# A change to a kernel

A Trainium2 kernel in raw Bass. Each change is traced through the code before it is run; then its result is given, and at the end why.

## The inputs

From the reference program:

~~~python
kernel_name = 'mk_flamingo_gated_d1_seqx_r4_81bc9b'
~~~

The reference program's inputs, by name, type and shape:

~~~text
x: float32 [4, 1024, 256]
ctx_1024: float32 [4, 154, 256]
g_xattn: float32 [1]
g_ffn: float32 [1]
L0_xattn_Wq: float32 [256, 256]
L0_xattn_bq: float32 [256]
L0_xattn_Wk: float32 [256, 256]
L0_xattn_bk: float32 [256]
L0_xattn_Wv: float32 [256, 256]
L0_xattn_bv: float32 [256]
L0_xattn_Wo: float32 [256, 256]
L0_xattn_bo: float32 [256]
L0_ffn_W1: float32 [256, 1024]
L0_ffn_b1: float32 [1024]
L0_ffn_W2: float32 [1024, 256]
L0_ffn_b2: float32 [256]
~~~

## The kernel

This version passes the check below. Parts that the changes do not touch are left out, as marked.

~~~python
import concourse.bass as bass
from concourse import mybir
from contextlib import ExitStack
B, T, S, D, F = 4, 1024, 154, 256, 1024
P = 128
TILES = 4
GROUP = TILES * P
GROUPS = B * T // GROUP
PER_BATCH = T // GROUP
KD = D // P
KF = F // P
HID_RING = 4
SR = S - P
TOPK = 32
ROUNDS = TOPK // 8
STEPS = 4 * ROUNDS + 1
SCALE = float(D) ** -0.5
EPS = 1e-5
WARM_UPS = 8
TAKEN = -3.4e38
PIECES = [(0, S), (S, B * S)]
def gated_block(nc, x, x_t, w_k, w_q, ctx_t, w_vo, small, w1, w2, out):
    f32, f32r = mybir.dt.float32, mybir.dt.float32r
    ALU, ACT = mybir.AluOpType, mybir.ActivationFunctionType
    stack = ExitStack()
    with stack:
        def sb(name, shape, dt=f32):
            return stack.enter_context(nc.sbuf_tensor(name, shape, dt))
        def bank(name):
            return stack.enter_context(nc.psum_tensor(name, [P, 512], f32))
        def sem(name):
            return stack.enter_context(nc.semaphore(name))
        with ExitStack() as early:
            def sb_early(name, shape, dt=f32):
                return early.enter_context(nc.sbuf_tensor(name, shape, dt))
            wk_in = sb_early("wk_in", [P, KD, D + 1])
            wq_in = sb_early("wq_in", [P, KD, D + 1])
# ... lines 38 to 45 left out
            w1_in = sb_early("w1_in", [P, KD, F])
        x2b = sb("x2b", [P, TILES, D])
        hid = sb("hid", [P, HID_RING, GROUP])
        hid_hi = sb("hid_hi", [P, KF, GROUP], f32r)
        hid_lo = sb("hid_lo", [P, KF, GROUP], f32r)
        w2_in = sb("w2_in", [P, KF, D])
        x_all = sb("x_all", [P, GROUPS, TILES * D])
        small_in = sb("small_in", [P, 2 + KF + 2 * D])
        wk_t, bk = wk_in[:, :, 0:D], wk_in[:, :, D:D + 1]
# ... lines 55 to 105 left out
        z_ps = [bank("z_ps0"), bank("z_ps1")]
        tr_ps = [bank("tr_ps0"), bank("tr_ps1")]
        sc_ps = [bank("sc_ps0"), bank("sc_ps1")]
        y_ps = [bank("y_ps0"), bank("y_ps1")]
        last_z_ps = z_ps + sc_ps
        k_ps = [z_ps, [y_ps[1], tr_ps[1]]]
        key_ps = [tr_ps, z_ps]
        k_loaded, q_loaded, vo_loaded, small_loaded = sem("k_loaded"), sem("q_loaded"), sem("vo_loaded"), sem("small_loaded")
        ctx_loaded = [sem("ctx_first_loaded"), sem("ctx_others_loaded")]
# ... lines 115 to 126 left out
        vals_ps_made, vals_copied = sem("vals_ps_made"), sem("vals_copied")
        first_biased, others_biased = sem("first_biased"), sem("others_biased")
        vals_hi_made, vals_lo_made = sem("vals_hi_made"), sem("vals_lo_made")
        rest_moved = sem("rest_moved")
        w1_hi_made, w2_hi_made, b2_made = sem("w1_hi_made"), sem("w2_hi_made"), sem("b2_made")
        w1_lo_made, w2_lo_made = sem("w1_lo_made"), sem("w2_lo_made")
        stats1_step, norm1_step = sem("stats1_step"), sem("norm1_step")
        xt_hi_made, xt_lo_made = sem("xt_hi_made"), sem("xt_lo_made")
        first_xt_hi_made, first_xt_lo_made = sem("first_xt_hi_made"), sem("first_xt_lo_made")
        scores_made, scaled_part, scaled_made = sem("scores_made"), sem("scaled_part"), sem("scaled_made")
        topk_step, probs_made = sem("topk_step"), sem("probs_made")
        picked_made, rest_copied, inv_made = sem("picked_made"), sem("rest_copied"), sem("inv_made")
        pt_ps_made, pt_hi_made, pt_lo_made, att_made = sem("pt_ps_made"), sem("pt_hi_made"), sem("pt_lo_made"), sem("att_made")
        x2_made, stats2_step, norm2_step, x2n_made = sem("x2_made"), sem("stats2_step"), sem("norm2_step"), sem("x2n_made")
        x2nt_ps_made, x2nt_hi_made, x2nt_lo_made = sem("x2nt_ps_made"), sem("x2nt_hi_made"), sem("x2nt_lo_made")
        z_made, hid_made, hid_hi_made = sem("z_made"), sem("hid_made"), sem("hid_hi_made")
        hid_lo_made, last_lo_made = sem("hid_lo_made"), sem("last_lo_made")
        x2b_made, ffn_made, y_made, y_stored = sem("x2b_made"), sem("ffn_made"), sem("y_made"), sem("y_stored")
        vector_waited, pool_waited = sem("vector_waited"), sem("pool_waited")
        def above_zero(count):
            return not isinstance(count, int) or count > 0
        def apart(eng, waited, index):
            if not isinstance(index, int):
                eng.sem_inc(waited, 1)
        def sweep(eng, turn):
            turn(None, None, 0)
            turn(0, None, 1)
            turn(1, 0, 2)
            with eng.Fori(2, GROUPS - 1) as i:
                turn(i, i - 1, i + 1)
            turn(GROUPS - 1, GROUPS - 2, None)
            turn(None, GROUPS - 1, None)
        block = stack.enter_context(nc.Block())
        @block.sync
        def _(sp):
            def load_xt(i):
                if isinstance(i, int) and i == 1:
                    sp.wait_ge(first_xt_lo_made, 2)
                else:
                    sp.wait_ge(xt_lo_made, i - 1)
                sp.dma_start(xt_in[:], x_t[bass.ds(i, 1)].rearrange("a p k n -> p (a k) n")).then_inc(xt_loaded, 16)
            def load_x(i):
                sp.wait_ge(x_loaded, 16 * i)
                sp.dma_start(x_all[:, bass.ds(i, 1), :], x[bass.ds(i, 1)].rearrange("a p n -> p a n")).then_inc(x_loaded, 16)
            def store(i):
                for p in range(2):
                    cols = slice(2 * p * D, 2 * (p + 1) * D)
                    sp.wait_ge(y_made, 2 * i + p + 1)
                    sp.dma_start(out[bass.ds(i, 1), :, cols].rearrange("a p n -> p a n"),
                                 y[:, 2 * p:2 * p + 2, :].rearrange("p j d -> p (j d)").unsqueeze(1)).then_inc(y_stored, 16)
            sp.dma_start(wk_in[:], w_k).then_inc(k_loaded, 16)
            sp.dma_start(wq_in[:], w_q).then_inc(q_loaded, 16)
            sp.dma_start(x_all[:, 0, :], x[0]).then_inc(x_loaded, 16)
            sp.dma_start(xt_in[:], x_t[0]).then_inc(xt_loaded, 16)
            sp.dma_start(wvo_in[:], w_vo).then_inc(vo_loaded, 16)
            sp.dma_start(small_in[:], small).then_inc(small_loaded, 16)
            sp.dma_start(ctx_in[:, :, S:B * S], ctx_t[:, :, S:B * S]).then_inc(ctx_loaded[1], 16)
            sp.dma_start(w1_in[:], w1).then_inc(w1_loaded, 16)
            load_xt(1)
            sp.dma_start(w2_in[:], w2).then_inc(w2_loaded, 16)
            load_x(1)
            load_x(2)
            load_xt(2)
            sp.wait_ge(others_biased, 1)
            for b in range(1, B):
                for r in range(3):
                    sp.dma_start(stacked[32 * r:32 * (r + 1), b - 1, :], values[32 * (b - 1):32 * b, B + 1, :]).then_inc(rest_moved, 16)
            load_x(3)
            load_xt(3)
            store(0)
            with sp.Fori(4, GROUPS) as i:
                load_x(i)
                load_xt(i)
                store(i - 3)
            with sp.Fori(GROUPS - 3, GROUPS) as i:
                store(i)
            sp.wait_ge(y_stored, 2 * 16 * GROUPS)
        @block.tensor
        def _(pe):
            mm = pe.matmul
            def warm_up():
                pe.wait_ge(vector_zeroed, 1)
                for _ in range(WARM_UPS):
                    mm(y_ps[0][:, 0:P], ones[:], ones[:], start=True, stop=True)
            def project_keys(h, m):
                lo, hi = PIECES[h]
                if h == 0 and m == 0:
                    pe.wait_ge(k_loaded, 16)
                if m == 0:
                    pe.wait_ge(ctx_loaded[h], 16)
                for k in range(KD):
                    last = mm(k_ps[h][m][:, 0:hi - lo], wk_t[:, k, m * P:(m + 1) * P], ctx_in[:, k, lo:hi],
                              start=k == 0, stop=k == KD - 1)
                last.then_inc(k_proj_ps_made, 1)
            def fold_keys(h, m):
                lo, hi = PIECES[h]
                if h == 1:
                    pe.wait_ge(vals_copied, 2)
                if h == 0:
                    pe.wait_ge(wq_step, 3 * KD)
                for k in range(KD):
                    pe.wait_ge(k_proj_made, KD * h + k + 1)
                    last = mm(key_ps[h][m][:, 0:hi - lo], wq[:, k, m * P:(m + 1) * P], k_proj[:, k, lo:hi],
                              start=k == 0, stop=k == KD - 1)
                last.then_inc(keys_ps_made, 1)
            def bias_scores(h):
                lo, hi = PIECES[h]
                if h == 0:
                    pe.wait_ge(wide_made, 1)
                else:
                    pe.wait_ge(sbias_made, 1)
                for k in range(KD):
                    last = mm(y_ps[1][:, 0:hi - lo], bq_wide[:, k, :], k_proj[:, k, lo:hi], start=k == 0, stop=k == KD - 1)
                last.then_inc(sbias_ps_made, 1)
            def fold_values(m):
                pe.wait_ge(vo_loaded, 16)
                for k in range(KD):
                    last = mm(z_ps[m][:, 0:D], wv[:, k, m * P:(m + 1) * P], wo_t[:, k, :], start=k == 0, stop=k == KD - 1)
                last.then_inc(wvo_ps_made, 1)
            def fold_value_bias():
                pe.wait_ge(wide_made, 2)
                for k in range(KD):
                    last = mm(y_ps[0][:, 0:D], bv_wide[:, k, :], wo_t[:, k, :], start=k == 0, stop=k == KD - 1)
                last.then_inc(wvo_ps_made, 1)
            def values_of(n):
# ... lines 252 to 283 left out
            def transpose_picked(a, p):
                if isinstance(a, int) and a == 0 and p == 0:
                    pe.wait_ge(consts_made, 1)
                pe.wait_ge(rest_copied, 2 * a + p + 1)
                if above_zero(2 * (a - 1) + p + 1):
                    pe.wait_ge(x2nt_lo_made, 2 * (a - 1) + p + 1)
                for c in range(2):
                    for t in range(2):
                        last = pe.transpose(tr_ps[p][:, (2 * c + t) * P:(2 * c + t + 1) * P],
                                            picked[:, 2 * p + t, c * P:(c + 1) * P], ident[:])
                last.then_inc(pt_ps_made, 1)
            def attend(a, p):
                pe.wait_ge(pt_lo_made, 4 * a + 2 * p + 2)
                if p == 0:
                    pe.wait_ge(vals_lo_made, 2 if isinstance(a, int) and a < PER_BATCH else 4)
                    if above_zero(2 * (a - 1)):
                        pe.wait_ge(y_made, 2 * (a - 1))
                else:
                    pe.wait_ge(x2_made, TILES * a + 2)
                b = a // PER_BATCH
                for t in range(2):
                    dst = y_ps[0][:, t * D:(t + 1) * D]
                    rows = slice(t * P, (t + 1) * P)
                    hi, lo, rest = (v[:, bass.ds(b, 1), :].rearrange("p o d -> p (o d)") for v in (vals_hi, vals_lo, vals_rest))
                    mm(dst, pt_hi[:, 0, rows], hi, start=True, stop=False)
                    mm(dst, pt_hi[:, 0, rows], lo, start=False, stop=False)
                    mm(dst, pt_lo[:, rows], hi, start=False, stop=False)
                    last = mm(dst, pt_hi[0:96, 1, rows], rest[0:96], start=False, stop=True)
                last.then_inc(att_made, 1)
            def transpose_x2n(a, p):
                pe.wait_ge(x2n_made, TILES * a + 2 * p + 2)
                pe.wait_ge(pt_lo_made, 4 * a + 2 * p + 2)
                for k in range(KD):
                    for t in range(2):
                        last = pe.transpose(tr_ps[p][:, (2 * k + t) * P:(2 * k + t + 1) * P],
                                            x2n[:, 2 * p + t, k * P:(k + 1) * P], ident[:])
                last.then_inc(x2nt_ps_made, 1)
            def ffn_in(g, c, banks):
                if c == 0:
                    pe.wait_ge(x2nt_lo_made, 2 * g + 2)
                if above_zero(KF * g + c - len(banks) + 1):
                    pe.wait_ge(hid_made, KF * g + c - len(banks) + 1)
                dst = banks[c % len(banks)]
                cols = slice(c * P, (c + 1) * P)
                for k in range(KD):
                    mm(dst[:], w1_hi[:, k, cols], x2nt_hi[:, k, :], start=k == 0, stop=False)
                    mm(dst[:], w1_hi[:, k, cols], x2nt_lo[:, k, :], start=False, stop=False)
                    last = mm(dst[:], w1_lo[:, k, cols], x2nt_hi[:, k, :], start=False, stop=k == KD - 1)
                last.then_inc(z_made, 1)
            def ffn_out(a, g, j):
                dst = y_ps[1 - j // 2][:, (j % 2) * D:(j % 2 + 1) * D]
                rows = slice(j * P, (j + 1) * P)
                if j == 0:
                    if isinstance(g, int) and g == 0:
                        pe.wait_ge(w2_lo_made, 1)
                    if above_zero(2 * g - 1):
                        pe.wait_ge(y_made, 2 * g - 1)
                    pe.wait_ge(hid_hi_made, KF * g + KF - 1)
                if j == 2:
                    pe.wait_ge(x2_made, TILES * (g + 1 if a is None else a + 1))
                    if above_zero(2 * g):
                        pe.wait_ge(y_made, 2 * g)
                for c in range(KF):
                    if j == 0 and c == KF - 1:
                        pe.wait_ge(hid_hi_made, KF * g + KF)
                    mm(dst, hid_hi[:, c, rows], w2_hi[:, c, :], start=c == 0, stop=False)
                    mm(dst, hid_hi[:, c, rows], w2_lo[:, c, :], start=False, stop=False)
                for c in range(KF):
                    if j == 0 and c == 0:
                        pe.wait_ge(hid_lo_made, (KF - 1) * (g + 1))
                    if j == 0 and c == KF - 1:
                        pe.wait_ge(last_lo_made, g + 1)
                    last = mm(dst, hid_lo[:, c, rows], w2_hi[:, c, :], start=False, stop=c == KF - 1)
                if j % 2:
                    last.then_inc(ffn_made, 1)
            def first_turn():
                fold_values(0)
                fold_values(1)
                fold_value_bias()
                values_of(0)
                values_of(1)
                scores(0, 1)
                project_keys(1, 0)
                transpose_picked(0, 0)
                project_keys(1, 1)
                fold_keys(1, 0)
                attend(0, 0)
                fold_keys(1, 1)
                transpose_picked(0, 1)
                bias_scores(1)
                attend(0, 1)
                scores(1, 0)
                transpose_x2n(0, 0)
                values_of(2)
                values_of(3)
                values_of(4)
                transpose_x2n(0, 1)
                values_of(5)
                scores(1, 1)
                pe.wait_ge(w1_lo_made, KD)
                pe.wait_ge(sbias_made, 2)
                pe.wait_ge(other_keys_lo_made, 1)
                pe.wait_ge(vals_copied, B + 2)
            def turn(a, g, n):
                if a is None and g is None:
                    scores(n, 0)
                    return
                if g is None:
                    first_turn()
                    return
                banks = last_z_ps if a is None else z_ps
                ffn_in(g, 0, banks)
                if a is not None and above_zero(g):
                    scores(a, 1)
                ffn_in(g, 1, banks)
                ffn_in(g, 2, banks)
                if a is not None:
                    transpose_picked(a, 0)
                ffn_in(g, 3, banks)
                ffn_in(g, 4, banks)
                if a is not None:
                    attend(a, 0)
                ffn_in(g, 5, banks)
                ffn_in(g, 6, banks)
                if a is not None:
                    transpose_picked(a, 1)
                ffn_in(g, 7, banks)
                ffn_out(a, g, 0)
                if a is not None:
                    attend(a, 1)
                ffn_out(a, g, 1)
                if n is not None:
                    scores(n, 0)
                if a is not None:
                    transpose_x2n(a, 0)
                ffn_out(a, g, 2)
                if a is not None:
                    transpose_x2n(a, 1)
                ffn_out(a, g, 3)
# ... lines 423 to 431 left out
        def _(act):
            func = act.activation
            act.dma_start(ctx_in[:, :, 0:S], ctx_t[:, :, 0:S]).then_inc(ctx_loaded[0], 16)
            def copy_k(h, m):
                lo, hi = PIECES[h]
                act.wait_ge(k_proj_ps_made, KD * h + m + 1)
                func(k_proj[:, m, lo:hi], k_ps[h][m][:, 0:hi - lo], ACT.Identity, bias=bk[:, m, :]).then_inc(k_proj_made, 1)
            def first_keys_to_hi():
                for m in range(KD):
                    act.wait_ge(keys_ps_made, m + 1)
                    func(keys[:, m, 0:S], tr_ps[m][:, 0:S], ACT.Copy).then_inc(keys_hi_made, 1)
            def other_keys_to_hi(m):
                act.wait_ge(keys_ps_made, KD + m + 1)
                func(keys_f32[:, m, :], z_ps[m][:, 0:(B - 1) * S], ACT.Copy).then_inc(keys_copied, 1)
                func(keys_by_batch[:, m, 1:B, 0, :], z_ps[m][:, 0:(B - 1) * S].rearrange("p (b s) -> p b s", s=S),
                     ACT.Copy).then_inc(keys_hi_made, 1)
            def copy_score_bias(h):
                lo, hi = PIECES[h]
                act.wait_ge(sbias_ps_made, h + 1)
                func(score_bias[:, lo:hi], y_ps[1][:, 0:hi - lo], ACT.Copy).then_inc(sbias_made, 1)
            def take_tanh():
                act.wait_ge(small_loaded, 16)
                func(tanh_g[:], small_in[:, 0:2], ACT.Tanh).then_inc(tanh_made, 1)
            def fold_wvo():
                act.wait_ge(tanh_made, 1)
                for m in range(KD):
                    act.wait_ge(wvo_ps_made, m + 1)
                    func(wvo[:, m, :], z_ps[m][:, 0:D], ACT.Identity, scale=tanh_g[:, 0:1]).then_inc(wvo_made, 1)
            def scale_bv():
                act.wait_ge(wvo_ps_made, 3)
                func(vo_part[:, 0, :], y_ps[0][:, 0:D], ACT.Identity, scale=tanh_g[:, 0:1]).then_inc(bv_scaled, 1)
            def copy_values(n):
                act.wait_ge(vals_ps_made, n + 1)
                func(values[:, n, :], z_ps[n % 2][:, 0:D], ACT.Copy).then_inc(vals_copied, 1)
            def first_values_to_hi():
                act.wait_ge(first_biased, 1)
                func(vals_hi[:, 0, :], values[:, 0, :], ACT.Copy).then_inc(vals_hi_made, 1)
                func(vals_rest[:, 0, :], values[:, 1, :], ACT.Copy).then_inc(vals_hi_made, 1)
            def other_values_to_hi():
                act.wait_ge(others_biased, 1)
                func(vals_hi[:, 1:B, :], values[:, 2:B + 1, :], ACT.Copy).then_inc(vals_hi_made, 1)
                act.wait_ge(rest_moved, 16 * 3 * (B - 1))
                func(vals_rest[0:96, 1:B, :], stacked[:], ACT.Copy).then_inc(vals_hi_made, 1)
            def w1_to_hi(k):
                act.wait_ge(w1_loaded, 16)
                func(w1_hi[:, k, :], w1_in[:, k, :], ACT.Copy).then_inc(w1_hi_made, 1)
            def w2_to_hi():
                act.wait_ge(w2_loaded, 16)
                func(w2_hi[:], w2_in[:], ACT.Identity, scale=tanh_g[:, 1:2]).then_inc(w2_hi_made, 1)
            def first_xt_to_hi(p):
                act.wait_ge(xt_loaded, 16)
                rows = slice(2 * p * P, 2 * (p + 1) * P)
                func(xt_hi[:, :, rows], xt_in[:, :, rows], ACT.Copy).then_inc(first_xt_hi_made, 1)
            def xt_to_hi(n):
                act.wait_ge(xt_loaded, 16 * (n + 1))
                act.wait_ge(scores_made, 2 * n)
                func(xt_hi[:], xt_in[:], ACT.Copy).then_inc(xt_hi_made, 1)
            def exps(a, p):
                for t in range(2):
                    j = 2 * p + t
                    act.wait_ge(topk_step, (2 * a + p) * STEPS + 3)
                    func(probs[:, j, :], score[:, j, :], ACT.Exp, bias=neg_max[:, j:j + 1], scale=SCALE).then_inc(probs_made, 1)
            def pt_to_hi(a, p):
                act.wait_ge(pt_ps_made, 2 * a + p + 1)
                if above_zero(2 * a + p):
                    act.wait_ge(att_made, 2 * a + p)
                func(pt_hi[:], tr_ps[p][:].rearrange("p (k c) -> p k c", k=2), ACT.Copy).then_inc(pt_hi_made, 1)
            def x2nt_to_hi(a, p):
                act.wait_ge(x2nt_ps_made, 2 * a + p + 1)
                func(x2nt_hi[:, :, 2 * p * P:2 * (p + 1) * P], tr_ps[p][:].rearrange("p (k c) -> p k c", k=KD),
                     ACT.Copy).then_inc(x2nt_hi_made, 1)
            def relu(g, c, banks):
                act.wait_ge(z_made, KF * g + c + 1)
                if c >= HID_RING:
                    act.wait_ge(hid_lo_made, (KF - 1) * g + c - HID_RING + 1)
                elif c < HID_RING - 1 and above_zero(g):
                    act.wait_ge(hid_lo_made, (KF - 1) * (g - 1) + c + KF - HID_RING + 1)
                elif above_zero(g):
                    act.wait_ge(last_lo_made, g)
                func(hid_hi[:, c, :], banks[c % len(banks)][:], ACT.Relu, bias=b1[:, c:c + 1]).then_inc(hid_hi_made, 1)
                func(hid[:, c % HID_RING, :], banks[c % len(banks)][:], ACT.Relu, bias=b1[:, c:c + 1]).then_inc(hid_made, 1)
            def first_turn():
                copy_score_bias(0)
                take_tanh()
                fold_wvo()
                scale_bv()
                exps(0, 0)
                w1_to_hi(0)
                copy_values(0)
                copy_values(1)
                w1_to_hi(1)
                copy_k(1, 0)
                pt_to_hi(0, 0)
                first_values_to_hi()
                copy_k(1, 1)
                exps(0, 1)
                xt_to_hi(1)
                other_keys_to_hi(0)
                pt_to_hi(0, 1)
                other_keys_to_hi(1)
                copy_score_bias(1)
                w2_to_hi()
                x2nt_to_hi(0, 0)
                copy_values(2)
                copy_values(3)
                copy_values(4)
                x2nt_to_hi(0, 1)
                copy_values(5)
            def turn(a, g, n):
                if a is None and g is None:
                    copy_k(0, 0)
                    copy_k(0, 1)
                    first_xt_to_hi(0)
                    first_keys_to_hi()
                    first_xt_to_hi(1)
                    return
                if a is not None and g is None:
                    first_turn()
                    return
                if a is not None:
                    exps(a, 0)
                banks = last_z_ps if a is None else z_ps
                relu(g, 0, banks)
                if n is not None:
                    xt_to_hi(n)
                relu(g, 1, banks)
                relu(g, 2, banks)
                if a is not None:
                    pt_to_hi(a, 0)
                    exps(a, 1)
                for c in range(3, 6):
                    relu(g, c, banks)
                relu(g, 6, banks)
                if a is not None:
                    pt_to_hi(a, 1)
                relu(g, 7, banks)
                if isinstance(g, int) and g == 0:
                    other_values_to_hi()
                if a is not None:
                    x2nt_to_hi(a, 0)
                    x2nt_to_hi(a, 1)
            sweep(act, turn)
        @block.vector
        def _(dve):
            def prepare_keys():
                nc.vector.memset(ones[:], 1.0).then_inc(vector_zeroed, 1)
                dve.wait_ge(q_loaded, 16)
                for k in range(KD):
                    nc.vector.bn_stats(wq_stats[:, k, :], wq[:, k, :]).then_inc(wq_step, 1)
                for k in range(KD):
                    dve.wait_ge(wq_step, k + 1)
                    nc.vector.bn_aggr(wq_mean[:, k, :], wq_stats[:, k, :]).then_inc(wq_step, 1)
                for k in range(KD):
                    dve.wait_ge(wq_step, KD + k + 1)
                    nc.vector.tensor_scalar(wq[:, k, :], wq[:, k, :], wq_mean[:, k, 0:1], None, ALU.subtract).then_inc(wq_step, 1)
                dve.wait_ge(vector_zeroed, 1)
                for k in range(KD):
                    last = nc.vector.tensor_scalar(bq_wide[:, k, :], ones[:], bq[:, k, :], None, ALU.mult)
                last.then_inc(wide_made, 1)
            def first_keys_to_lo():
                for m in range(KD):
                    dve.wait_ge(keys_hi_made, m + 1)
                    nc.vector.tensor_tensor(keys[:, m, S:2 * S], tr_ps[m][:, 0:S], keys[:, m, 0:S], ALU.subtract).then_inc(keys_lo_made, 1)
            def widen_bv():
                dve.wait_ge(vo_loaded, 16)
                for k in range(KD):
                    last = nc.vector.tensor_scalar(bv_wide[:, k, :], ones[:], bv[:, k, :], None, ALU.mult)
                last.then_inc(wide_made, 1)
            def w2_to_lo():
                dve.wait_ge(w2_hi_made, 1)
                nc.vector.scalar_tensor_tensor(w2_lo[:], w2_in[:], tanh_g[:, 1:2], w2_hi[:], ALU.mult,
                                               ALU.subtract).then_inc(w2_lo_made, 1)
            def stats_x(n):
                dve.wait_ge(x_loaded, 16 * (n + 1))
                if above_zero(2 * n):
                    dve.wait_ge(norm1_step, 2 * n)
                apart(dve, vector_waited, n)
                for j in range(TILES):
                    rows = x_all[:, bass.ds(n, 1), j * D:(j + 1) * D].rearrange("p o d -> p (o d)")
                    nc.vector.bn_stats(stats1[:, j, :], rows).then_inc(stats1_step, 1)
                for j in range(TILES):
                    dve.wait_ge(stats1_step, 2 * TILES * n + j + 1)
                    apart(dve, vector_waited, n)
                    nc.vector.bn_aggr(mv1[:, j, :], stats1[:, j, :]).then_inc(stats1_step, 1)
            def first_xt_to_lo(p):
                dve.wait_ge(first_xt_hi_made, p + 1)
                rows = slice(2 * p * P, 2 * (p + 1) * P)
                nc.vector.tensor_tensor(xt_lo[:, :, rows], xt_in[:, :, rows], xt_hi[:, :, rows],
                                        ALU.subtract).then_inc(first_xt_lo_made, 1)
            def scale_scores(a, p):
# ... lines 622 to 625 left out
                for t in range(2):
# ... lines 627 to 629 left out
                    nc.vector.scalar_tensor_tensor(score[:, j, :], sc_ps[t][:, S:2 * S], norm1[:, 1, j:j + 1],
                                                   score_bias[:, bass.ds(at, S)], ALU.mult, ALU.add).then_inc(scaled_part, 1)
                for t in range(2):
                    j = 2 * p + t
                    dve.wait_ge(scaled_part, TILES * a + j + 1)
                    apart(dve, vector_waited, a)
                    nc.vector.scalar_tensor_tensor(score[:, j, :], sc_ps[t][:, 0:S], norm1[:, 1, j:j + 1],
                                                   score[:, j, :], ALU.mult, ALU.add).then_inc(scaled_made, 1)
            def topk_round(a, p, r):
                done = (2 * a + p) * STEPS
                at = 0 if r == 0 else 4 * r + 1
                for t in range(2):
                    j = 2 * p + t
                    if r == 0:
                        dve.wait_ge(scaled_made, TILES * a + j + 1)
                    else:
                        dve.wait_ge(topk_step, done + at - 1 + t)
                    apart(dve, vector_waited, a)
                    nc.vector.max(top[:, j, 8 * r:8 * r + 8], score[:, j, :] if r == 0 else left[:, j, :]).then_inc(topk_step, 1)
                if r == 0:
                    dve.wait_ge(topk_step, done + 2)
                    nc.vector.tensor_scalar(neg_max[:, 2 * p:2 * p + 2], top[:, 2 * p:2 * p + 2, 0], -SCALE, None,
                                            ALU.mult).then_inc(topk_step, 1)
                for t in range(2):
                    j = 2 * p + t
                    dve.wait_ge(topk_step, done + at + 1 + t)
                    apart(dve, vector_waited, a)
                    nc.vector.match_replace(left[:, j, :], top[:, j, 8 * r:8 * r + 8], score[:, j, :] if r == 0 else left[:, j, :],
                                            TAKEN).then_inc(topk_step, 1)
            def pick(a, p):
                for t in range(2):
                    j = 2 * p + t
                    dve.wait_ge(topk_step, (2 * a + p) * STEPS + STEPS - 1 + t)
                    dve.wait_ge(probs_made, TILES * a + j + 1)
                    nc.vector.scalar_tensor_tensor(picked[:, j, 0:S], left[:, j, :], TAKEN, probs[:, j, :], ALU.is_equal, ALU.mult,
                                                   accum_out=denom[:, j:j + 1]).then_inc(picked_made, 1)
            def copy_rest(a, p):
                dve.wait_ge(picked_made, TILES * a + 2 * p + 2)
                if isinstance(a, int) and a == 0 and p == 0:
                    dve.wait_ge(pool_zeroed, 5)
                rest = picked[:, 2 * p:2 * p + 2, P:2 * P].rearrange("p j (r c) -> p j r c", c=32)
                nc.vector.tensor_copy(rest[:, :, 1:3, 0:SR], rest[:, :, 0:1, 0:SR].to_broadcast([P, 2, 2, SR])).then_inc(rest_copied, 1)
            def invert(a, p):
                dve.wait_ge(picked_made, TILES * a + 2 * p + 2)
                nc.vector.reciprocal(inv_denom[:, 2 * p:2 * p + 2], denom[:, 2 * p:2 * p + 2]).then_inc(inv_made, 1)
            def pt_to_lo(a, p):
                dve.wait_ge(pt_hi_made, 2 * a + p + 1)
                nc.vector.tensor_tensor(pt_lo[:], tr_ps[p][:, 0:2 * P], pt_hi[:, 0, :], ALU.subtract).then_inc(pt_lo_made, 1)
                nc.vector.tensor_tensor(pt_hi[32:64, 1, :], tr_ps[p][32:64, 2 * P:4 * P], pt_hi[32:64, 1, :],
                                        ALU.subtract).then_inc(pt_lo_made, 1)
            def residual(a, p):
                dve.wait_ge(att_made, 2 * a + p + 1)
                dve.wait_ge(inv_made, 2 * a + p + 1)
                if above_zero(2 * (a - 1) + p + 1):
                    dve.wait_ge(x2b_made, 2 * (a - 1) + p + 1)
                apart(dve, vector_waited, a)
                for t in range(2):
                    j = 2 * p + t
                    rows = x_all[:, bass.ds(a, 1), j * D:(j + 1) * D].rearrange("p o d -> p (o d)")
                    nc.vector.scalar_tensor_tensor(x2[:, j, :], y_ps[0][:, t * D:(t + 1) * D], inv_denom[:, j:j + 1], rows,
                                                   ALU.mult, ALU.add).then_inc(x2_made, 1)
                for t in range(2):
                    j = 2 * p + t
                    dve.wait_ge(x2_made, TILES * a + j + 1)
                    nc.vector.bn_stats(stats2[:, j, :], x2[:, j, :]).then_inc(stats2_step, 1)
                for t in range(2):
                    j = 2 * p + t
                    dve.wait_ge(stats2_step, 2 * TILES * a + 4 * p + t + 1)
                    apart(dve, vector_waited, a)
                    nc.vector.bn_aggr(mv2[:, j, :], stats2[:, j, :]).then_inc(stats2_step, 1)
            def x2nt_to_lo(a, p):
                dve.wait_ge(x2nt_hi_made, 2 * a + p + 1)
                cols = slice(2 * p * P, 2 * (p + 1) * P)
                nc.vector.tensor_tensor(x2nt_lo[:, :, cols], tr_ps[p][:].rearrange("p (k c) -> p k c", k=KD),
                                        x2nt_hi[:, :, cols], ALU.subtract).then_inc(x2nt_lo_made, 1)
            def last_hid_to_lo(g):
                dve.wait_ge(hid_hi_made, KF * g + KF)
                dve.wait_ge(hid_made, KF * g + KF)
                if above_zero(2 * g):
                    dve.wait_ge(ffn_made, 2 * g)
                nc.vector.tensor_tensor(hid_lo[:, KF - 1, :], hid[:, (KF - 1) % HID_RING, :], hid_hi[:, KF - 1, :],
                                        ALU.subtract).then_inc(last_lo_made, 1)
            def output(g, p):
                dve.wait_ge(ffn_made, 2 * g + p + 1)
                dve.wait_ge(x2b_made, 2 * g + 2)
                if above_zero(32 * g):
                    dve.wait_ge(y_stored, 32 * g)
                nc.vector.tensor_tensor(y[:, 2 * p:2 * p + 2, :], y_ps[1 - p][:].rearrange("p (j d) -> p j d", j=2),
                                        x2b[:, 2 * p:2 * p + 2, :], ALU.add).then_inc(y_made, 1)
            def first_turn():
                scale_scores(0, 0)
                for r in range(ROUNDS):
                    topk_round(0, 0, r)
                pick(0, 0)
                copy_rest(0, 0)
                invert(0, 0)
                scale_scores(0, 1)
                topk_round(0, 1, 0)
                pt_to_lo(0, 0)
                for r in range(1, ROUNDS):
                    topk_round(0, 1, r)
                pick(0, 1)
                copy_rest(0, 1)
                invert(0, 1)
                residual(0, 0)
                pt_to_lo(0, 1)
                stats_x(1)
                residual(0, 1)
                scale_scores(1, 0)
                x2nt_to_lo(0, 0)
                topk_round(1, 0, 0)
                x2nt_to_lo(0, 1)
                dve.wait_ge(sbias_made, 2)
            def turn(a, g, n):
                if a is None and g is None:
                    stats_x(n)
                    first_xt_to_lo(0)
                    first_keys_to_lo()
                    first_xt_to_lo(1)
                    widen_bv()
                    dve.wait_ge(sbias_made, 1)
                    return
                if a is not None and g is None:
                    first_turn()
                    return
                if a is not None and above_zero(g):
                    scale_scores(a, 0)
                    topk_round(a, 0, 0)
                if above_zero(g):
                    x2nt_to_lo(g, 1)
                if a is not None:
                    topk_round(a, 0, 1)
                    topk_round(a, 0, 2)
                if above_zero(g):
                    output(g - 1, 1)
                if a is not None:
                    topk_round(a, 0, 3)
                    pick(a, 0)
                    copy_rest(a, 0)
                    invert(a, 0)
                    scale_scores(a, 1)
                    topk_round(a, 1, 0)
                    topk_round(a, 1, 1)
                    pt_to_lo(a, 0)
                    topk_round(a, 1, 2)
                    topk_round(a, 1, 3)
                    pick(a, 1)
                    copy_rest(a, 1)
                    invert(a, 1)
                    if isinstance(g, int) and g == 0:
                        w2_to_lo()
                    residual(a, 0)
                    pt_to_lo(a, 1)
                last_hid_to_lo(g)
                if n is not None:
                    stats_x(n)
                if a is not None:
                    residual(a, 1)
                output(g, 0)
                if a is not None:
                    x2nt_to_lo(a, 0)
                else:
                    output(g, 1)
            prepare_keys()
            sweep(dve, turn)
        @block.gpsimd
        def _(pool):
            def prepare():
                nc.gpsimd.memset(ident[:], 0.0).then_inc(pool_zeroed, 1)
                nc.gpsimd.memset(first_rest[:], 0.0).then_inc(pool_zeroed, 1)
                nc.gpsimd.memset(other_rest[:], 0.0).then_inc(pool_zeroed, 1)
                nc.gpsimd.memset(neg_half[:], -0.5).then_inc(pool_zeroed, 1)
                nc.gpsimd.memset(picked[:], 0.0).then_inc(pool_zeroed, 1)
                pool.wait_ge(pool_zeroed, 5)
                nc.gpsimd.affine_select(out=ident[:], in_=ident[:], compare_op=ALU.not_equal, fill=1.0, base=0,
                                        pattern=[[-1, P]], channel_multiplier=1).then_inc(consts_made, 1)
            def stack_first_rest():
                pool.wait_ge(ctx_loaded[0], 16)
                for r in range(3):
                    for k in range(KD):
                        last = nc.gpsimd.tensor_copy(first_rest[:, k, 32 * r:32 * r + SR], ctx_in[:, k, P:S])
                    last.then_inc(rest_made, 1)
            def place_other_rests():
                pool.wait_ge(ctx_loaded[1], 16)
                for k in range(KD):
                    last = nc.gpsimd.tensor_copy(other_rest[:, k, 0:32 * (B - 1)].rearrange("p (b s) -> p b s", s=32)[:, :, 0:SR],
                                                 ctx_in[:, k, S:B * S].rearrange("p (b s) -> p b s", s=S)[:, :, P:S])
                last.then_inc(rest_made, 1)
            def other_keys_to_lo():
                pool.wait_ge(keys_copied, KD)
                pool.wait_ge(keys_hi_made, 2 * KD)
                nc.gpsimd.tensor_tensor(keys_by_batch[:, :, 1:B, 1, :], keys_f32[:].rearrange("p k (b s) -> p k b s", s=S),
                                        keys_by_batch[:, :, 1:B, 0, :], ALU.subtract).then_inc(other_keys_lo_made, 1)
            def scale_bo():
                pool.wait_ge(tanh_made, 1)
                nc.gpsimd.tensor_scalar(vo_part[:, 1, :], bo, tanh_g[:, 0:1], 1.0, ALU.mult, ALU.mult).then_inc(bo_scaled, 1)
            def add_value_bias():
                pool.wait_ge(bo_scaled, 1)
                pool.wait_ge(bv_scaled, 1)
                nc.gpsimd.tensor_tensor(vo_bias[:], vo_part[:, 0, :], vo_part[:, 1, :], ALU.add).then_inc(vo_bias_made, 1)
                pool.wait_ge(vo_bias_made, 1)
                pool.wait_ge(vals_copied, 2)
                wide = vo_bias[:].unsqueeze(1).to_broadcast([P, 2, D])
                nc.gpsimd.tensor_tensor(values[:, 0:2, :], values[:, 0:2, :], wide, ALU.add).then_inc(first_biased, 1)
            def bias_other_values():
                pool.wait_ge(vals_copied, B + 2)
                wide = vo_bias[:].unsqueeze(1).to_broadcast([P, B, D])
                nc.gpsimd.tensor_tensor(values[:, 2:B + 2, :], values[:, 2:B + 2, :], wide, ALU.add).then_inc(others_biased, 1)
            def first_values_to_lo():
                pool.wait_ge(vals_hi_made, 2)
                nc.gpsimd.tensor_tensor(vals_lo[:, 0, :], values[:, 0, :], vals_hi[:, 0, :], ALU.subtract).then_inc(vals_lo_made, 1)
                pool.wait_ge(vals_lo_made, 1)
                nc.gpsimd.tensor_tensor(vals_rest[64:96, 0, :], values[64:96, 1, :], vals_rest[64:96, 0, :],
                                        ALU.subtract).then_inc(vals_lo_made, 1)
                pool.wait_ge(vals_lo_made, 2)
            def other_values_to_lo():
                pool.wait_ge(vals_hi_made, 4)
                nc.gpsimd.tensor_tensor(vals_lo[:, 1:B, :], values[:, 2:B + 1, :], vals_hi[:, 1:B, :],
                                        ALU.subtract).then_inc(vals_lo_made, 1)
                pool.wait_ge(vals_lo_made, 3)
                nc.gpsimd.tensor_tensor(vals_rest[64:96, 1:B, :], stacked[64:96], vals_rest[64:96, 1:B, :],
                                        ALU.subtract).then_inc(vals_lo_made, 1)
                pool.wait_ge(vals_lo_made, 4)
            def w1_to_lo(k):
                pool.wait_ge(w1_hi_made, k + 1)
                nc.gpsimd.tensor_tensor(w1_lo[:, k, :], w1_in[:, k, :], w1_hi[:, k, :], ALU.subtract).then_inc(w1_lo_made, 1)
            def scale_b2():
                pool.wait_ge(tanh_made, 1)
                for t in range(2):
                    nc.gpsimd.tensor_scalar(b2_pair[:, t, :], b2, tanh_g[:, 1:2], 1.0, ALU.mult, ALU.mult).then_inc(b2_made, 1)
            def xt_to_lo(n):
                pool.wait_ge(xt_hi_made, n)
                nc.gpsimd.tensor_tensor(xt_lo[:], xt_in[:], xt_hi[:], ALU.subtract).then_inc(xt_lo_made, 1)
            def rstd_x(n):
                pool.wait_ge(stats1_step, 2 * TILES * (n + 1))
                if above_zero(TILES * n):
                    pool.wait_ge(scaled_made, TILES * n)
                apart(pool, pool_waited, n)
                nc.gpsimd.tensor_scalar(norm1[:, 0, :], mv1[:, :, 1], EPS, 1.0, ALU.add, ALU.mult).then_inc(norm1_step, 1)
                pool.wait_ge(norm1_step, 2 * n + 1)
                nc.gpsimd.tensor_tensor(norm1[:, 1, :], norm1[:, 0, :], neg_half[:], ALU.pow).then_inc(norm1_step, 1)
            def normalise_x2(a, p):
                cols = slice(2 * p, 2 * p + 2)
                pool.wait_ge(stats2_step, 2 * TILES * a + 4 * p + 4)
                apart(pool, pool_waited, a)
                nc.gpsimd.tensor_scalar(norm2[:, 0, cols], mv2[:, cols, 1], EPS, 1.0, ALU.add, ALU.mult).then_inc(norm2_step, 1)
                nc.gpsimd.tensor_scalar(norm2[:, 1, cols], mv2[:, cols, 0], -1.0, 0.0, ALU.mult, ALU.add).then_inc(norm2_step, 1)
                pool.wait_ge(norm2_step, 6 * a + 3 * p + 1)
                nc.gpsimd.tensor_tensor(norm2[:, 2, cols], norm2[:, 0, cols], neg_half[:, 0:2], ALU.pow).then_inc(norm2_step, 1)
                pool.wait_ge(norm2_step, 6 * a + 3 * p + 3)
                if above_zero(2 * (a - 1) + p + 1):
                    pool.wait_ge(x2nt_ps_made, 2 * (a - 1) + p + 1)
                apart(pool, pool_waited, a)
                for t in range(2):
                    j = 2 * p + t
                    nc.gpsimd.tensor_scalar(x2n[:, j, :], x2[:, j, :], norm2[:, 1, j:j + 1], norm2[:, 2, j:j + 1],
                                            ALU.add, ALU.mult).then_inc(x2n_made, 1)
            def add_b2(g, p):
                if above_zero(2 * (g - 1) + p + 1):
                    pool.wait_ge(y_made, 2 * (g - 1) + p + 1)
                pool.wait_ge(x2_made, TILES * g + 2 * p + 2)
                pair = slice(2 * p, 2 * p + 2)
                nc.gpsimd.tensor_tensor(x2b[:, pair, :], x2[:, pair, :], b2_pair[:], ALU.add).then_inc(x2b_made, 1)
            def hid_to_lo(g, c):
                pool.wait_ge(hid_hi_made, KF * g + c + 1)
                pool.wait_ge(hid_made, KF * g + c + 1)
                if above_zero(2 * g):
                    pool.wait_ge(ffn_made, 2 * g)
                nc.gpsimd.tensor_tensor(hid_lo[:, c, :], hid[:, c % HID_RING, :], hid_hi[:, c, :], ALU.subtract).then_inc(hid_lo_made, 1)
            def first_turn():
                place_other_rests()
                scale_b2()
                add_value_bias()
                w1_to_lo(0)
                first_values_to_lo()
                w1_to_lo(1)
                xt_to_lo(1)
                normalise_x2(0, 0)
                rstd_x(1)
                normalise_x2(0, 1)
                other_keys_to_lo()
                bias_other_values()
                add_b2(0, 0)
            def turn(a, g, n):
                if a is None and g is None:
                    rstd_x(n)
                    stack_first_rest()
                    scale_bo()
                    return
                if a is not None and g is None:
                    first_turn()
                    return
                add_b2(g, 1)
                for c in range(KF - 1):
                    hid_to_lo(g, c)
                if n is not None:
                    xt_to_lo(n)
                if a is not None:
                    normalise_x2(a, 0)
                if n is not None:
                    rstd_x(n)
                if a is not None:
                    normalise_x2(a, 1)
                    add_b2(a, 0)
                if isinstance(g, int) and g == 0:
                    other_values_to_lo()
            prepare()
            sweep(pool, turn)
def kernel(x, ctx_1024, g_xattn, g_ffn, L0_xattn_Wq, L0_xattn_bq, L0_xattn_Wk, L0_xattn_bk, L0_xattn_Wv, L0_xattn_bv,
           L0_xattn_Wo, L0_xattn_bo, L0_ffn_W1, L0_ffn_b1, L0_ffn_W2, L0_ffn_b2):
    import numpy as np
    import concourse.bacc as bacc
    from concourse.bass_utils import run_bass_kernel_spmd
    def by_partition(a):
        a = np.asarray(a)
        return a.reshape(-1, P, a.shape[-1]).transpose(1, 0, 2)
    def column(v):
        return by_partition(np.asarray(v)[:, None])
    def everywhere(v):
        v = np.asarray(v)
        return np.broadcast_to(v, (P, v.size))
# ... lines 951 to 965 left out
    args = [nc.dram_tensor(k, v.shape, mybir.dt.float32, kind="ExternalInput").ap() for k, v in arrays.items()]
    out = nc.dram_tensor("out", (GROUPS, P, TILES * D), mybir.dt.float32, kind="ExternalOutput").ap()
# ... lines 968 to 971 left out
~~~

## The check

Each version is built for the chip and then run in the instruction-level simulator with its race detector on. The run must end, and the outputs must be finite and agree with the reference within bounds. A version can fail by a data race, a semaphore race, a deadlock, NaN or inf, wrong values, a read of memory that it has not written, or a refusal by the build. The simulator fills memory that was never written with NaN and refuses most reads of bytes that still belong to an earlier tile.

## Change 1, to the kernel above

~~~diff
--- before.py
+++ after.py
@@ -16,7 +16,7 @@
 STEPS = 4 * ROUNDS + 1
 SCALE = float(D) ** -0.5
 EPS = 1e-5
-WARM_UPS = 8
+WARM_UPS = 7
 TAKEN = -3.4e38
 PIECES = [(0, S), (S, B * S)]
 def gated_block(nc, x, x_t, w_k, w_q, ctx_t, w_vo, small, w1, w2, out):
@@ -142,6 +142,7 @@
         z_made, hid_made, hid_hi_made = sem("z_made"), sem("hid_made"), sem("hid_hi_made")
         hid_lo_made, last_lo_made = sem("hid_lo_made"), sem("last_lo_made")
         x2b_made, ffn_made, y_made, y_stored = sem("x2b_made"), sem("ffn_made"), sem("y_made"), sem("y_stored")
+        last_y_made = sem("last_y_made")
         vector_waited, pool_waited = sem("vector_waited"), sem("pool_waited")
         def above_zero(count):
             return not isinstance(count, int) or count > 0
@@ -168,12 +169,11 @@
             def load_x(i):
                 sp.wait_ge(x_loaded, 16 * i)
                 sp.dma_start(x_all[:, bass.ds(i, 1), :], x[bass.ds(i, 1)].rearrange("a p n -> p a n")).then_inc(x_loaded, 16)
-            def store(i):
-                for p in range(2):
-                    cols = slice(2 * p * D, 2 * (p + 1) * D)
-                    sp.wait_ge(y_made, 2 * i + p + 1)
-                    sp.dma_start(out[bass.ds(i, 1), :, cols].rearrange("a p n -> p a n"),
-                                 y[:, 2 * p:2 * p + 2, :].rearrange("p j d -> p (j d)").unsqueeze(1)).then_inc(y_stored, 16)
+            def store(i, p):
+                cols = slice(2 * p * D, 2 * (p + 1) * D)
+                sp.wait_ge(y_made, 2 * i + p + 1)
+                sp.dma_start(out[bass.ds(i, 1), :, cols].rearrange("a p n -> p a n"),
+                             y[:, 2 * p:2 * p + 2, :].rearrange("p j d -> p (j d)").unsqueeze(1)).then_inc(y_stored, 16)
             sp.dma_start(wk_in[:], w_k).then_inc(k_loaded, 16)
             sp.dma_start(wq_in[:], w_q).then_inc(q_loaded, 16)
             sp.dma_start(x_all[:, 0, :], x[0]).then_inc(x_loaded, 16)
@@ -193,14 +193,21 @@
                     sp.dma_start(stacked[32 * r:32 * (r + 1), b - 1, :], values[32 * (b - 1):32 * b, B + 1, :]).then_inc(rest_moved, 16)
             load_x(3)
             load_xt(3)
-            store(0)
+            store(0, 0)
+            store(0, 1)
             with sp.Fori(4, GROUPS) as i:
                 load_x(i)
                 load_xt(i)
-                store(i - 3)
-            with sp.Fori(GROUPS - 3, GROUPS) as i:
-                store(i)
-            sp.wait_ge(y_stored, 2 * 16 * GROUPS)
+                store(i - 3, 0)
+                store(i - 3, 1)
+            with sp.Fori(GROUPS - 3, GROUPS - 1) as i:
+                store(i, 0)
+                store(i, 1)
+            store(GROUPS - 1, 0)
+            for t in range(2):
+                sp.wait_ge(last_y_made, t + 1)
+                sp.dma_start(out[GROUPS - 1, :, (2 + t) * D:(3 + t) * D], y[:, 2 + t, :]).then_inc(y_stored, 16)
+            sp.wait_ge(y_stored, 16 * (2 * GROUPS + 1))
         @block.tensor
         def _(pe):
             mm = pe.matmul
@@ -354,8 +361,7 @@
                     if j == 0 and c == KF - 1:
                         pe.wait_ge(last_lo_made, g + 1)
                     last = mm(dst, hid_lo[:, c, rows], w2_hi[:, c, :], start=False, stop=c == KF - 1)
-                if j % 2:
-                    last.then_inc(ffn_made, 1)
+                last.then_inc(ffn_made, 1)
             def first_turn():
                 fold_values(0)
                 fold_values(1)
@@ -552,7 +558,7 @@
                     exps(a, 0)
                 banks = last_z_ps if a is None else z_ps
                 relu(g, 0, banks)
-                if n is not None:
+                if n is not None and above_zero(g):
                     xt_to_hi(n)
                 relu(g, 1, banks)
                 relu(g, 2, banks)
@@ -561,6 +567,8 @@
                     exps(a, 1)
                 for c in range(3, 6):
                     relu(g, c, banks)
+                if n is not None and not above_zero(g):
+                    xt_to_hi(n)
                 relu(g, 6, banks)
                 if a is not None:
                     pt_to_hi(a, 1)
@@ -705,12 +713,12 @@
             def last_hid_to_lo(g):
                 dve.wait_ge(hid_hi_made, KF * g + KF)
                 dve.wait_ge(hid_made, KF * g + KF)
-                if above_zero(2 * g):
-                    dve.wait_ge(ffn_made, 2 * g)
+                if above_zero(TILES * g):
+                    dve.wait_ge(ffn_made, TILES * g)
                 nc.vector.tensor_tensor(hid_lo[:, KF - 1, :], hid[:, (KF - 1) % HID_RING, :], hid_hi[:, KF - 1, :],
                                         ALU.subtract).then_inc(last_lo_made, 1)
             def output(g, p):
-                dve.wait_ge(ffn_made, 2 * g + p + 1)
+                dve.wait_ge(ffn_made, TILES * g + 2 * p + 2)
                 dve.wait_ge(x2b_made, 2 * g + 2)
                 if above_zero(32 * g):
                     dve.wait_ge(y_stored, 32 * g)
@@ -740,6 +748,13 @@
                 topk_round(1, 0, 0)
                 x2nt_to_lo(0, 1)
                 dve.wait_ge(sbias_made, 2)
+            def last_outputs():
+                g = GROUPS - 1
+                dve.wait_ge(x2b_made, 2 * g + 2)
+                dve.wait_ge(y_stored, 32 * g)
+                for t in range(2):
+                    dve.wait_ge(ffn_made, TILES * g + 2 + t + 1)
+                    nc.vector.tensor_tensor(y[:, 2 + t, :], y_ps[0][:, t * D:(t + 1) * D], x2b[:, 2 + t, :], ALU.add).then_inc(last_y_made, 1)
             def turn(a, g, n):
                 if a is None and g is None:
                     stats_x(n)
@@ -789,7 +804,7 @@
                 if a is not None:
                     x2nt_to_lo(a, 0)
                 else:
-                    output(g, 1)
+                    last_outputs()
             prepare_keys()
             sweep(dve, turn)
         @block.gpsimd
@@ -893,8 +908,8 @@
             def hid_to_lo(g, c):
                 pool.wait_ge(hid_hi_made, KF * g + c + 1)
                 pool.wait_ge(hid_made, KF * g + c + 1)
-                if above_zero(2 * g):
-                    pool.wait_ge(ffn_made, 2 * g)
+                if above_zero(TILES * g):
+                    pool.wait_ge(ffn_made, TILES * g)
                 nc.gpsimd.tensor_tensor(hid_lo[:, c, :], hid[:, c % HID_RING, :], hid_hi[:, c, :], ALU.subtract).then_inc(hid_lo_made, 1)
             def first_turn():
                 place_other_rests()
~~~

### Trace

1. The diff in order:
 - `WARM_UPS` goes from 8 to 7: matmuls into `y_ps[0][:, 0:P]`.
 - New semaphore `last_y_made`.
 - `store(i)` becomes `store(i, p)`, one DMA per call on `y`, `out`, `y_made`, `y_stored`.
 - The SP tail covers groups 1 to 4 and then 5 and 6 in loops, then `store(GROUPS - 1, 0)`, then two DMAs of one tile each behind `last_y_made`. The final wait is `16 * (2 * GROUPS + 1)`.
 - `ffn_out` increments `ffn_made` for every j.
 - ACT: for g = 0, `xt_to_hi(n)` moves from after relu 0 to after relu 5.
 - `last_hid_to_lo`, `output`, `hid_to_lo`: thresholds on `ffn_made` rescaled.
 - New `last_outputs` replaces `output(g, 1)` in the last turn: reads `y_ps[0]` and `x2b`, writes `y[:, 2:4]`.

2. Constants: GROUPS = 4 * 1024 / 512 = 8, TILES = 4, KF = 8, KD = 2, D = 256. The seven warm-ups each use `start=True, stop=True`, and nothing in the printed code counts them. This closes.

3. Are the `ffn_made` counts consistent? Each group now adds 4. For g = 0, `output(0, 0)` waits for 2, so j = 0 and 1 are complete. `output(g - 1, 1)` waits for 4(g-1) + 4 = 4g, so j = 3 is complete. For g = 3, `hid_to_lo` and `last_hid_to_lo` wait for 12, which is all of groups 0 to 2. For g = 7 they wait for 28. The old values 2g meant the same points. The final count is 32. Every printed waiter on `ffn_made` is rescaled.

4. Does a dropped `y_made` increment starve a wait? `output(7, 1)` no longer runs, so `y_made` ends at 15. `store(7, 0)` waits for 2 * 7 + 1 = 15, which `output(7, 0)` supplies. In the last turn `ffn_out` waits for 2 * 7 - 1 = 13 at j = 0 and 14 at j = 2. `add_b2(7, 1)` waits for 2 * 6 + 2 = 14. `attend(7, ...)` waits for 12. None needs 16.

5. `y_stored` total: groups 0 to 6 give 7 * 32 = 224, `store(7, 0)` gives 240, and the two single-tile DMAs give 272. The last wait is 16 * 17 = 272, the full sum, so every DMA has landed. Could the wait for 224 in `last_outputs` be met by a wrong increment? `output(7, 0)` waited on the same queue for 224 first, and `store(7, 0)` is issued only after its `y_made` increment. At that point 224 is already the complete sum of the earlier stores. No mixture is possible.

6. Loops on SP: `Fori(4, 8)` stores groups 1, 2, 3, 4; `Fori(5, 7)` stores 5 and 6; then 7 is split. The split destinations are columns 512:768 and 768:1024 of `out[7]`, with sources `y[:, 2, :]` and `y[:, 3, :]`, each [128, 256]. `last_y_made` gets 1 and 2 from completed Vector instructions, and SP waits for t + 1. Each source tile is written before its DMA.

7. Does moving `xt_to_hi(2)` in turn (1, 0, 2) create a cycle? It needs `xt_loaded` >= 48, from `load_xt(2)`, which waits for `xt_lo_made` >= 1, from Pool's first turn. It also needs `scores_made` >= 4. The bodies of `scores` are partly left out, but its calls (0 and 1) precede this turn on PE. Its consumers are `xt_to_lo(2)`, which Pool reaches only after `hid_to_lo(0, 6)`, and `scores(2, 0)`, after `ffn_out(.., 1)`. Relu 6 does not wait for either. PE's `ffn_out` j = 0 needs `hid_hi_made` and the lo semaphores, which do not depend on `xt_to_lo(2)` or `scores(2, 0)`. For a loop variable g, `above_zero(g)` is true, so the old place is kept. No cycle appears.

8. Operands of `last_outputs`: `y_ps[0][:, t*D:(t+1)*D]` is one PSUM input, `x2b[:, 2 + t, :]` is one SBUF input, and the output is SBUF. All are [128, 256], which is legal for Vector. `x2b` is covered by `x2b_made` >= 16. `y[:, 2:4]` was drained by the wait for 224, and `store(7, 0)` reads only tiles 0 and 1.

9. PSUM in `last_outputs`. `ffn_out` uses `dst = y_ps[1 - j // 2][:, (j % 2) * D:(j % 2 + 1) * D]`. For j = 2 this is `y_ps[0][:, 0:256]`; for j = 3 it is `y_ps[0][:, 256:512]`. A bank is [P, 512] fp32, 2 KiB, so both halves are in one bank on all four quadrants. For t = 0 Vector waits for 28 + 2 + 0 + 1 = 31, which is the completion of j = 2. What holds PE's j = 3 back until that read is over? In the last turn a is None, so `ffn_out(a, g, 2)` is directly followed by `ffn_out(a, g, 3)`. In `ffn_out` all waits lie under `j == 0` or `j == 2`; j = 3 has none. PE therefore issues 16 matmuls with `hid_hi`, then 8 with `hid_lo`, into columns 256:512 while Vector reads columns 0:256.

10. Do disjoint columns save it? The columns are distinct bytes, and the `start=True` of j = 3 clears bits but not the data of j = 2, so the values alone would survive in an address-only view. The Trainium skill's page on PSUM, however, states that a TensorE write and a VectorE read in the same bank and quadrant at one time raise `PSUM_COLLISION`, with disjoint columns too, and that the hardware does not arbitrate. The guard must be by bank and quadrant.

11. Is the overlap real in time? The j = 2 increment releases Vector while j = 3 is next on PE, with 24 matmuls of 256 columns each. The Vector read of 256 fp32 elements takes several hundred nanoseconds. Vector might be late from `output(7, 0)`, but that needs only j = 1 and has all of j = 2 to finish. The overlap is expected, and nothing excludes it on any schedule.

12. Was such sharing already present? `residual` waits for `att_made`, incremented after both halves of `y_ps[0]`, and `attend(a, 1)` waits for `x2_made` >= 4a + 2. `output(g, 0)` reads `y_ps[1]` after j = 1, while j = 2 goes to `y_ps[0]`. `ffn_in` waits for `hid_made` before reusing a bank. `first_keys_to_lo` waits for ACT's read of the same bank. The printed handoffs keep whole banks apart; the new t = 0 read is the exception. The t = 1 read waits for 32, after all PE work, and is clean.

13. Weighing: counts, DMA shapes, `y_stored` totals and the moved `xt_to_hi` all close. One fault remains: the read of `y_ps[0][:, 0:D]` at `ffn_made` >= 31 beside the unguarded writes of j = 3 into the same bank. The forecast is a PSUM bank conflict reported as a data race in the last turn. The doubt is whether the detector counts disjoint columns of one bank.

Verdict before the run: it fails with a data race (chance of passing: 14 in 100).

### Result

The version failed with a data race.

~~~text
PsumBankConflict: PSUM bank conflict (core 0): DVE READ(y_ps0) and the earlier PE WRITE(y_ps0) both use PSUM bank 6, partitions 0-31, and nothing orders them: the earlier instruction is PE instruction #1576 and engine DVE is only synchronized with PE instructions through #1557.
Prior Instruction I-1225 :  PE Matmult out=[dt.float32@y_ps0_set+256:[[512, 128], [1, 256]]] in=[dt.float32r@w2_hi_set+512:[[2048, 128], [1, 256]], dt.float32r@hid_lo_set+1408:[[4096, 128], [1, 128]]] start_tensor_calc=False stop_tensor_calc=False tile_size=(128, 128) tile_position=(0, 0) 
Current Instruction I-2524 : DVE TensorTensor wait:S[ffn_made]>=31 out=[dt.float32@y_set+512:[[1024, 128], [1, 256]]] in=[dt.float32@y_ps0_set:[[512, 128], [1, 256]], dt.float32@x2b_set+512:[[1024, 128], [1, 256]]] op=AluOpType.add  update:S[last_y_made]++1
~~~

## Trying a fix

Step 9 found this fault. The DVE read at `ffn_made` >= 31 is I-2524. PE #1576 writes `y_ps0` from column 256, which is j = 3, past #1557, where DVE's synchronization ends. The repair gives that last tile the idle bank `tr_ps[0]` and keeps the early first read.

~~~diff
--- before.py
+++ after.py
@@ -340,4 +340,6 @@
             def ffn_out(a, g, j):
                 dst = y_ps[1 - j // 2][:, (j % 2) * D:(j % 2 + 1) * D]
+                if a is None and j == TILES - 1:
+                    dst = tr_ps[0][:, 0:D]
                 rows = slice(j * P, (j + 1) * P)
                 if j == 0:
@@ -755,5 +757,6 @@
                 for t in range(2):
                     dve.wait_ge(ffn_made, TILES * g + 2 + t + 1)
-                    nc.vector.tensor_tensor(y[:, 2 + t, :], y_ps[0][:, t * D:(t + 1) * D], x2b[:, 2 + t, :], ALU.add).then_inc(last_y_made, 1)
+                    src = (y_ps[0], tr_ps[0])[t]
+                    nc.vector.tensor_tensor(y[:, 2 + t, :], src[:, 0:D], x2b[:, 2 + t, :], ALU.add).then_inc(last_y_made, 1)
             def turn(a, g, n):
                 if a is None and g is None:
~~~

The last j = 3 no longer touches the bank that Vector reads at 31; its own result is read at 32. `tr_ps[0]` has no transposes in the last turn, and `ffn_in(7, 0)` waits for `x2nt_lo_made` >= 16, behind both engines' last reads. No count or space changes. The new risk is a wrong source tile or a hidden second fault; both look small, since the remaining counts close. Chance of passing: 93 in 100.

The patched version passed the check.

The run confirms that no bank conflict or other fault remains in the simulator; the patched version was not run on a chip. The patch cures the fault. It adds no wait and keeps every part of the change, the early read at 31 included, at the price of occupying `tr_ps[0]` for the last tile. In the last turn Vector reads that bank only at `ffn_made` >= 32, after the last matmul.

## Why change 1 failed

The accesses of two engines to PSUM must be ordered by bank and quadrant, not by address. That is the rule of the Trainium skill's page on PSUM, and the check applies it too. Before the change, `output(g, 1)` waited for `2 * g + p + 1` = 16, an increment that came only after j = 3, so all writes to the bank were over.

The fault is real on a chip where the two accesses overlap: the page reports `PSUM_COLLISION` and wrong reads, measured for a TensorE write against a VectorE read.

The trace in hindsight. The forecast was right. Steps 9 and 10 decided it, and both hold. Step 9's 16 + 8 = 24 matmuls agrees with the instruction numbers: #1576 is the 19th matmul after #1557, which is c = 2 of the lo loop of j = 3. The result settles step 13's doubt: the detector does count disjoint columns of one bank. The patched version leaves the counts of steps 3 to 6 alone, and it passed. Step 7 partly rested on left-out lines of `scores`; the patched version keeps the moved `xt_to_hi` as well.

To carry over. When a change releases a PSUM reader earlier, after part of a bank's writes, check whether the next matmuls of the producer still write that bank and quadrants, even at other columns, with nothing that orders them against the read. The same holds for any two engines that access one bank and quadrant.
